# A change to a kernel

A Trainium2 kernel in raw Bass. Each change is traced through the code before it is run; then its result is given, and at the end why.

## The inputs

From the reference program:

~~~python
kernel_name = 'mk_metaformer_d1_conv_nchw128_348d61'
_drawn_inputs = setup_inputs
def setup_inputs(seed: int = 0):
    np.random.seed(seed)
    _w = jnp.asarray
    def _rec_inputs():
        import jax
        import jax.numpy as jnp
        _gk = jax.random.key(seed)
        x = -0.000125 + 0.9999 * jax.random.normal(jax.random.fold_in(_gk, 1), (16, 128, 128, 128), jnp.float32)
        return x
    x = _rec_inputs()
    def _L0_conv_setup():
        import jax, jax.numpy as jnp
        import numpy as np
        HEADS = 4
        DIM_HEAD = 32
        DIM = 128
        HIDDEN = HEADS * DIM_HEAD
        key = jax.random.key(seed)
        k1, k2, k3, k4 = jax.random.split(key, 4)
        b, c, h, w = (16, DIM, 128, 128)
        x = jax.random.normal(k1, (b, c, h, w), dtype=jnp.float32)
        w_qkv = jax.random.normal(k2, (HIDDEN * 3, DIM), dtype=jnp.float32) * (1.0 / np.sqrt(DIM))
        w_out = jax.random.normal(k3, (DIM, HIDDEN), dtype=jnp.float32) * (1.0 / np.sqrt(HIDDEN))
        b_out = jax.random.normal(k4, (DIM,), dtype=jnp.float32) * 0.01
        g = jnp.ones((DIM,), dtype=jnp.float32)
        return {'x': x, 'w_qkv': w_qkv, 'w_out': w_out, 'b_out': b_out, 'g': g}
    _L0_conv_all = _L0_conv_setup()
    _L0_conv_in = {k: v for k, v in _L0_conv_all.items() if k in ('w_qkv', 'w_out', 'b_out', 'g', )}
    del _L0_conv_all
    def _L0_ffn_setup():
        import jax, jax.numpy as jnp
        import numpy as np
        BN_EPS = 1e-05
        key = jax.random.key(seed)
        k1, k2, k3 = jax.random.split(key, 3)
        B, T, I, H = (64, 2048, 128, 128)
        x = jax.random.normal(k1, (B, T, I), dtype=jnp.float32)
        W = jax.random.normal(k2, (H, I), dtype=jnp.float32) * (1.0 / np.sqrt(I))
        V = jnp.linalg.qr(jax.random.normal(k3, (H, H), dtype=jnp.float32))[0]
        gamma = jnp.ones((H,), dtype=jnp.float32)
        beta = jnp.zeros((H,), dtype=jnp.float32)
        return {'x': x, 'W': W, 'V': V, 'gamma': gamma, 'beta': beta}
    _L0_ffn_all = _L0_ffn_setup()
    _L0_ffn_in = {k: v for k, v in _L0_ffn_all.items() if k in ('W', 'V', 'gamma', 'beta', )}
    del _L0_ffn_all
    return {
        "x": x,
        "L0_conv_w_qkv": _L0_conv_in["w_qkv"],
        "L0_conv_w_out": _L0_conv_in["w_out"],
        "L0_conv_b_out": _L0_conv_in["b_out"],
        "L0_conv_g": _L0_conv_in["g"],
        "L0_ffn_W": _L0_ffn_in["W"],
        "L0_ffn_V": _L0_ffn_in["V"],
        "L0_ffn_gamma": _L0_ffn_in["gamma"],
        "L0_ffn_beta": _L0_ffn_in["beta"],
    }
def setup_inputs(seed=0):
    import zlib
    import numpy as np
    out = dict(_drawn_inputs(seed))
    spreads = {'L0_conv_g': (1.0, 0.2), 'L0_ffn_gamma': (1.0, 0.6), 'L0_ffn_beta': (0.0, 0.556)}
    factors = {'L0_conv_w_qkv': 8.0, 'L0_conv_w_out': 8.0}
    for name, (base, spread) in spreads.items():
        noise = np.random.default_rng([zlib.crc32(name.encode()), seed]).standard_normal(out[name].shape)
        drawn = base * np.exp(spread * noise) if base else spread * noise
        out[name] = jnp.asarray(drawn.astype(out[name].dtype))
    for name, factor in factors.items():
        out[name] = (out[name] * factor).astype(out[name].dtype)
    return out
~~~

## The kernel

This version passes the check below. Parts that the changes do not touch are left out, as marked.

~~~python
import numpy as np
import concourse.bass as bass
from concourse import mybir
from contextlib import ExitStack
F32 = mybir.dt.float32
I32 = mybir.dt.int32
ALU = mybir.AluOpType
ACT = mybir.ActivationFunctionType
AX = mybir.AxisListType.X
C = 128
HEADS = 4
DH = C // HEADS
CH = 512
TL = CH // 128
SEG = 1024
SG = 4
ST = CH // SG
# ... lines 18 to 27 left out
def build(nc, x, w_qkv, w_out, b_out, g, W, V, gamma, beta, out):
    B, _, N = x.shape
    NC = N // CH
    J = N // SEG
    NB = SEG // T
    COLS = B * J
    CC = COLS // 2
    XP = 1
    IPM = SEG // ST
    TOK = B * N
    assert J % SG == 0 and IPM % 4 == 0 and ST % T == 0 and SG % XP == 0 and NB % 2 == 0 and CC * GS <= 512
    assert WARM <= NG // 2
    assert B % 2 == 0 and ST == 2 * T and NB % 4 == 0
    assert WARM % 2 == 0 and CC % Q == 0 and CC == C and C == 4 * Q and XP == 1
# ... lines 42 to 47 stand in the diff
            return ctx.enter_context(nc.semaphore(name))
        def sb(name, shape, dt=F32, stack=ctx):
            return stack.enter_context(nc.sbuf_tensor(name, shape, dt))
        bank = [ctx.enter_context(nc.psum_tensor(f"bank{i}", [C, 512], F32)) for i in range(8)]
        ident = sb("ident", [C, C])
        VT = sb("VT", [C, C])
        WzT = sb("WzT", [C, C])
        zbias = sb("zbias", [C, 1])
        r_all = sb("r_all", [C, TOK // C])
        r_t = [sb(f"r_t{p}", [C, COLS // Q, T]) for p in range(2)]
        y = [sb(f"y{c}", [C, RING, GS, CC]) for c in range(2)]
        y_start = [sb(f"y_start{c}", [C, CC]) for c in range(2)]
        n_sweeps = sb("n_sweeps", [1, 1], I32)
        w_in, ident_ok = sem("w_in"), sem("ident_ok")
# ... lines 62 to 71 stand in the diff
            sem(s) for s in ("img_init", "img_rz", "gs_sb", "gT_ps", "gT_sb", "ctx_ps", "ctx_sb", "m_ps", "m_sb"))
        x2_in = [sem(f"x2_in{i}") for i in range(4)]
        q_in = [sem(f"q_in{i}") for i in range(4)]
        o_ps, o_sq, o_sum, o_var, o_rstd, o_nrm, on_ps, x1_sb, x1T_ps, s_bn, s_mv, s_var, s_rstd, gram_ps, s_kept, thT_sb = (
            sem(s) for s in ("o_ps", "o_sq", "o_sum", "o_var", "o_rstd", "o_nrm", "on_ps", "x1_sb", "x1T_ps", "s_bn", "s_mv", "s_var",
                             "s_rstd", "gram_ps", "s_kept", "thT_sb"))
        W_mid, qkv_mid = sem("W_mid"), sem("qkv_mid")
        x1_st = [sem(f"x1_st{i}") for i in range(4)]
        r_perm, rT_ps, rT_sb, r_st = (sem(s) for s in ("r_perm", "rT_ps", "rT_sb", "r_st"))
        bn_c, bn_ps, bn_var, bn_veps, bn_rstd, bn_w, bn_wps, bn_done = (
            sem(s) for s in ("bn_c", "bn_ps", "bn_var", "bn_veps", "bn_rstd", "bn_w", "bn_wps", "bn_done"))
        settled = {e.engine: sem(f"settled_{n}") for n, e in (("sp", nc.sync), ("pool", nc.gpsimd), ("dve", nc.vector))}
        r_in = [sem(f"r_in{p}") for p in range(2)]
        x1_in = [[sem(f"x1_in{c}{p}") for p in range(2)] for c in range(2)]
        out_st = [[sem(f"out_st{c}{p}") for p in range(2)] for c in range(2)]
        start_ok = [sem(f"start_ok{c}") for c in range(2)]
        r_wide = [sem(f"r_wide{c}") for c in range(2)]
        th_ok = [sem(f"th_ok{c}") for c in range(2)]
        z_done = [sem(f"z_done{c}") for c in range(2)]
        pre_ps = [sem(f"pre_ps{c}") for c in range(2)]
        y_sb = [sem(f"y_sb{c}") for c in range(2)]
        slot_free = [sem(f"slot_free{c}") for c in range(2)]
        a = ExitStack()
        def sa(name, shape, dt=F32):
            return sb(name, shape, dt, a)
# ... lines 97 to 103 left out
        WoT = sa("WoT", [C, C])
        bias_rows = sa("bias_rows", [C, C])
        WT = sa("WT", [C, C])
        head_mask = sa("head_mask", [C, C])
        tmp = sa("tmp", [C, C])
        small = sa("small", [C, 16])
        cert_row = sa("cert_row", [1, 4])
        minus_half = sa("minus_half", [C, TL])
        veps = sa("veps", [C, 3, TL])
        zeros = sa("zeros", [C, 2 * (C + 1)])
        rP = sa("rP", [C, 2, IPM, CC])
        rT = sa("rT", [C, 2, SEG])
        cov = sa("cov", [C, C + 1])
        Wz = sa("Wz", [C, C])
# ... lines 118 to 127 stand in the diff
        alpha = sa("alpha", [C, 4])
        Gs = sa("Gs", [C, C])
        GT = sa("GT", [C, C])
        ctxT = sa("ctxT", [C, C])
        MT = sa("MT", [C, C])
        ek = sa("ek", [C, 2, CH])
        ekT = sa("ekT", [C, 2, CH])
        q_mx = sa("q_mx", [C, TL * HEADS])
        qs = sa("qs", [C, 4, CH])
        q_sum = sa("q_sum", [C, TL * HEADS])
        q_inv = sa("q_inv", [C, 2, TL * HEADS])
        qhT = sa("qhT", [C, 2, CH])
        q_image = sa("q_image", [C, N])
        x2in = sa("x2in", [C, 4, CH])
        qin = sa("qin", [C, 4, CH])
        sq = sa("sq", [C, 2, CH])
        ssq = sa("ssq", [C, 2, TL])
        orstd = sa("orstd", [C, 2, TL])
        onT = sa("onT", [C, 2, CH])
        s6 = sa("s6", [C, TL, 6])
        smv = sa("smv", [C, 2, TL, 2])
        srstd = sa("srstd", [C, 2, TL])
        thT = sa("thT", [C, 2, TL, C + 1])
# ... lines 151 to 157 stand in the diff
        class Step:
            def __init__(self, b, s, k=None, last=B):
                self.b, self.s, self.k, self.last = b, s, k, last
            def has(self, lag):
                if not isinstance(self.b, int):
                    assert 2 * NC + self.s >= lag
                    return True
                n, end = self.b * NC + self.s - lag, (B if lag < NC else self.last) * NC
                if self.k is not None:
                    assert (0 <= n) == (0 <= n + NC - 1 - self.s) and (n < end) == (n + NC - 1 - self.s < end)
                return 0 <= n < end
            def upto(self, lag):
                return self.b * NC + (0 if self.k is None else self.k * 4) + self.s - lag + 1
            def slot(self, lag, ring):
                return (self.s - lag) % ring
            def in_slot(self, lag, ring):
                return self.b * (NC // ring) + (0 if self.k is None else self.k * (4 // ring)) + (self.s - lag) // ring + 1
# ... lines 175 to 183 left out
            def has(self, lag):
                if self.k is not None:
                    assert lag <= self.s < self.s + NC - HEAD
                return 0 <= self.s - lag < NC
# ... lines 188 to 210 left out
        r_banks = [[bank[3], bank[4]], [bank[6], bank[7]]]
# ... lines 212 to 222 left out
        z_b = [[bank[1], bank[2]], [bank[3], bank[4]]]
        r_b = [[bank[5], bank[0]], [bank[6], bank[7]]]
# ... lines 225 to 233 left out
        def scan_dma(sp):
# ... lines 235 to 240 left out
            with sp.Fori(0, sweeps) as w:
                start, turns = w * SWEEP + WARM, w * (NB // 2)
                def loads_r(blk, p, used):
                    if used is not None:
                        for c in range(2):
                            sp.wait_ge(th_ok[c], used)
                            settle(sp)
                    load_r(blk, p)
                def reload(c, blk, p, stored):
                    sp.wait_ge(out_st[c][p], stored * 16 * (B // 2))
                    settle(sp)
                    load_x1(sp, c, blk, p)
                def store(c, p, until, lo, hi, n, between=None):
                    sp.wait_ge(slot_free[c], w * SWEEP + RING + until)
                    settle(sp)
# ... lines 256 to 289 left out
                for p in range(2):
                    sp.wait_ge(out_st[0][p], (turns + NB // 2) * 16 * (B // 2))
                    settle(sp)
                    sp.wait_ge(out_st[1][p], ((late_stored + NB // 2 + 1) if p == 0 else (turns + NB // 2)) * 16 * (B // 2))
                    settle(sp)
# ... lines 295 to 344 left out
        def scan_vector(dve):
            def block_steps(group, p, loaded, first, ahead, skip=0):
                n = NG - skip
                def widen(g, c):
# ... lines 349 to 353 left out
                    dve.transpose(r_b[c][g % 2][:], r_t[q][:, c * (CC // Q):(c + 1) * (CC // Q), h * GS:(h + 1) * GS]
                                  .rearrange("p i u -> p u i").unsqueeze(3).to_broadcast([C, GS, CC // Q, Q])).then_inc(r_wide[c], 1)
                def scale(g, c):
# ... lines 357 to 365 left out
                    dve.tensor_tensor(th_t[c][:, g % 2], x1_t[c][tile][:, :, h * GS:(h + 1) * GS].rearrange("p q u -> p u q"),
                                      r_b[c][g % 2][:].rearrange("p (u q) -> p u q", u=GS), ALU.mult).then_inc(th_ok[c], 1)
                def turn(g, c):
# ... lines 369 to 372 left out
                    scale(g, c)
# ... lines 374 to 417 left out
        def _(sp):
# ... lines 419 to 425 left out
            sp.dma_start(b_rows[:], b_out.partition_broadcast(C)).then_inc(w_in, 16)
# ... lines 427 to 429 left out
            def load_a1(b, c):
                sp.dma_start(xin[:, c % 4, :].rearrange("c (s n) -> c s n", n=ST), chunk(b, c)).then_inc(x_in[c % 4], 16)
            def load_x2(b, c):
                sp.dma_start(x2in[:, c % 4, :].rearrange("c (s n) -> c s n", n=ST), chunk(b, c)).then_inc(x2_in[c % 4], 16)
            def load_q(c):
                sp.dma_start(qin[:, c % 4, :], q_image[:, c * CH:(c + 1) * CH]).then_inc(q_in[c % 4], 16)
            def store_x1(half, b, c):
                cols = bass.ds(b * J + (SG * (c // IPM) - half * CC), SG)
                src = x1o[:, c % 4, :].rearrange("c (s n) -> c s n", n=ST)
                blk, done = c % IPM * 2, x1_st[c % 4]
                if half == 0:
                    for k in range(2):
                        sp.dma_start(x1_s[0][blk + k, :, cols, :], src[:, :, k * T:(k + 1) * T]).then_inc(done, 16)
                    sp.sem_inc(done, 16)
                else:
                    sp.dma_start(x1_s[1][blk, :, cols, T // 2:T], src[:, :, 0:T // 2]).then_inc(done, 16)
                    sp.dma_start(x1_s[1][blk + 1, :, cols, :], src[:, :, T // 2:T // 2 + T]).then_inc(done, 16)
                    sp.dma_start(x1_s[1][(blk + 2) % NB, :, cols, 0:T // 2], src[:, :, T // 2 + T:ST]).then_inc(done, 16)
            def of(b, s):
                return (b + s // NC, s % NC)
# ... lines 450 to 458 stand in the diff
                        if S.has(A2):
# ... lines 460 to 471 stand in the diff
            with sp.Fori(2, B // 2 + 1) as b:
                image(b, NC, (0, 0))
            image(B // 2 + 1, NC, (0, 1))
            with sp.Fori(B // 2 + 2, B - 1) as b:
                image(b, NC, (1, 1))
            image(B - 1, NC, (1, 1))
            image(B, NC, (1, 1))
            image(B + 1, TAIL, (1, 1))
            for u in range(4):
                sp.wait_ge(x1_st[u], B * (NC // 4) * 48)
            sp.wait_ge(gram_ps, B * NC)
            load_x1(sp, 0, NB - 1, 1)
            load_x1(sp, 1, 0, 0)
# ... lines 485 to 487 left out
        def _(pe):
# ... lines 489 to 492 left out
            for i, s in enumerate(srcs):
                pe.transpose(bank[1][:, i * C:(i + 1) * C], s, ident[:]).then_inc(wT_ps, 1)
            pe.wait_ge(W_mid, 1)
            for i, s in enumerate([W_in[:], V_in[:]]):
                pe.transpose(bank[2][:, i * C:(i + 1) * C], s, ident[:]).then_inc(wT_ps, 1)
            pe.wait_ge(wT_sb, 6)
            pe.matmul(bank[3][:, 0:C], VT[:], VT[:], start=True, stop=True).then_inc(wT_ps, 1)
            pe.wait_ge(cert, 1)
            pe.transpose(bank[3][0:1, C:2 * C], small[:, 0:1], ident[:]).then_inc(wT_ps, 1)
            pe.matmul(bank[0][:, 0:2 * (C + 1)], zeros[:, 0:C], zeros[:], start=True, stop=False, skip_group_check=True)
            pe.wait_ge(setup, 1)
            def tile(t):
                return slice(t * C, (t + 1) * C)
            def step(S):
                if S.has(0):
                    pe.wait_ge(x_in[S.slot(0, 4)], 16 * S.in_slot(0, 4))
                    if S.has(1):
                        pe.wait_ge(xT_sb, S.upto(1))
                    for t in range(TL):
                        i = pe.transpose(xT_b[:, tile(t)], xin[:, S.slot(0, 4), tile(t)], ident[:])
                    i.then_inc(xT_ps, 1)
                if S.has(A2):
                    pe.wait_ge(q_in[S.slot(A2, 4)], 16 * S.in_slot(A2, 4))
                    if S.at(D):
                        pe.wait_ge(m_sb, S.b)
                    if S.has(A2 + 1):
                        pe.wait_ge(o_nrm, S.upto(A2 + 1))
                    for t in range(TL):
                        i = pe.matmul(o_b[:, tile(t)], qin[:, S.slot(A2, 4), tile(t)], MT[:], start=True, stop=True)
                    i.then_inc(o_ps, 1)
                if S.has(A2 + 1):
                    pe.wait_ge(o_nrm, S.upto(A2 + 1))
                    if S.has(5):
                        pe.wait_ge(qh_sb, S.upto(5))
                    for t in range(TL):
                        i = pe.transpose(oq_b[:, tile(t)], onT[:, S.slot(A2 + 1, 2), tile(t)], ident[:])
# ... lines 529 to 545 stand in the diff
                    if S.has(3):
                        pe.wait_ge(ek_sb, S.upto(3))
                    pe.matmul(k_b[:], WkT[:], xh[:, S.slot(2, 2), :], start=True, stop=True).then_inc(k_ps, 1)
                    if S.has(3):
                        pe.wait_ge(q_sub, S.upto(3))
                    if S.at(4):
                        pe.wait_ge(gT_sb, S.b)
                    if S.at(5):
                        pe.wait_ge(ctx_sb, S.b)
                    if S.at(6):
                        pe.wait_ge(m_sb, S.b)
                    for t in range(TL):
                        i = pe.matmul(q_b[:, tile(t)], xh[:, S.slot(2, 2), tile(t)], WqT[:], start=True, stop=True)
# ... lines 559 to 564 stand in the diff
                        i = pe.transpose(oq_b[:, tile(t)], qhT[:, S.slot(4, 2), tile(t)], ident[:])
                    i.then_inc(qh_ps, 1)
                if S.has(A2 + 2):
                    pe.wait_ge(x1_sb, S.upto(A2 + 2))
                    if S.has(A2 + 3):
                        pe.wait_ge(thT_sb, S.upto(A2 + 3))
                    for t in range(TL):
                        i = pe.transpose(x1T_b[:, tile(t)], x1o[:, S.slot(A2 + 2, 4), tile(t)], ident[:])
                    i.then_inc(x1T_ps, 1)
                if S.has(A2 + 4):
                    pe.wait_ge(thT_sb, S.upto(A2 + 4))
                    if S.has(3):
                        pe.wait_ge(g_res, S.upto(3))
                    if S.at(3):
                        pe.wait_ge(gs_sb, S.b)
                    for t in range(TL):
# ... lines 581 to 593 stand in the diff
                    if S.s == 3:
                        pe.wait_ge(gs_sb, S.b)
                        pe.transpose(q_b[:, 0:C], Gs[:], ident[:]).then_inc(gT_ps, 1)
                    elif S.s == 4:
                        pe.wait_ge(gT_sb, S.b)
                        pe.matmul(q_b[:, 0:C], WvT[:], GT[:], start=True, stop=True).then_inc(ctx_ps, 1)
                    else:
                        pe.wait_ge(ctx_sb, S.b)
                        pe.matmul(q_b[:, 0:C], ctxT[:], WoT[:], start=True, stop=True).then_inc(m_ps, 1)
            def tail(S):
                if S.has(0):
                    pe.wait_ge(q_in[S.slot(0, 4)], 16 * S.in_slot(0, 4))
                    if S.k is None and S.s < 2:
                        pe.wait_ge(m_sb, B)
                        pe.wait_ge(o_nrm, (B - 1) * NC)
                        pe.wait_ge(ek_sb, B * NC)
# ... lines 610 to 614 left out
                if S.has(2):
                    pe.wait_ge(o_nrm, S.upto(2))
                    pe.wait_ge(x1_sb, S.upto(3))
                    if S.k is None and S.s == 2:
                        pe.wait_ge(qh_sb, B * NC)
                    for t in range(TL):
                        i = pe.transpose(oq_b[:, tile(t)], onT[:, S.slot(2, 2), tile(t)], ident[:])
                    i.then_inc(on_ps, 1)
                if S.has(3):
# ... lines 624 to 628 left out
                    for t in range(TL):
                        i = pe.transpose(x1T_t[S.slot(3, 2)][:, tile(t)], x1o[:, S.slot(3, 4), tile(t)], ident[:])
# ... lines 631 to 638 left out
            for half in range(2):
                pe.wait_ge(r_perm, half + 1)
                for i in range(IPM):
                    t = pe.transpose(r_banks[half][i // 4][:, i % 4 * C:(i % 4 + 1) * C], rP[:, half, i, :], ident[:])
                    if i % 4 == 3:
                        t.then_inc(rT_ps, 1)
            pe.wait_ge(bn_c, 1)
            pe.matmul(bank[1][:, 0:C + 1], WT[:], cov[:], start=True, stop=True).then_inc(bn_ps, 1)
            pe.wait_ge(bn_w, 1)
            pe.transpose(bank[2][:, 0:C], Wz[:], ident[:]).then_inc(bn_wps, 1)
            pe.wait_ge(bn_done, 1)
            scan_tensor(pe)
        @block.scalar
        def _(act):
            act.wait_ge(wT_ps, 6)
            for i, d in enumerate([WqT[:], WkT[:], WvT[:], WoT[:]]):
                act.copy(d, bank[1][:, i * C:(i + 1) * C]).then_inc(wT_sb, 1)
# ... lines 656 to 666 stand in the diff
                if S.has(A2):
                    act.wait_ge(o_ps, S.upto(A2))
                    if S.has(A2 + 2):
                        act.wait_ge(o_sum, S.upto(A2 + 2))
                    act.activation(sq[:, S.slot(A2, 2), :], o_b[:], ACT.Square).then_inc(o_sq, 1)
                if S.has(3):
                    act.wait_ge(q_sub, S.upto(3))
                    act.activation(qs[:, S.slot(3, 4), :], qs[:, S.slot(3, 4), :], ACT.Exp).then_inc(q_exp, 1)
                if S.has(A2 + 3):
                    p = S.slot(A2 + 3, 2)
                    act.wait_ge(s_rstd, S.upto(A2 + 3))
                    if S.has(A2 + 5):
                        act.wait_ge(gram_ps, S.upto(A2 + 5))
                    for t in range(TL):
                        i = act.activation(thT[:, p, t, 0:C], x1T_b[:, t * C:(t + 1) * C], ACT.Copy, scale=srstd[:, p, t:t + 1])
# ... lines 682 to 695 stand in the diff
                    if S.has(A2 + 2):
                        act.wait_ge(on_ps, S.upto(A2 + 2))
                    for t in range(TL):
                        i = act.activation(onT[:, p, t * C:(t + 1) * C], o_b[:, t * C:(t + 1) * C], ACT.Copy,
                                           scale=orstd[:, p, t:t + 1])
                    i.then_inc(o_nrm, 1)
                if S.has(2):
                    act.wait_ge(k_max, S.upto(2))
                    if S.has(4):
                        act.wait_ge(ekT_ps, S.upto(4))
                    p = S.slot(2, 2)
                    act.activation(ek[:, p, :], k_b[:], ACT.Exp, bias=nmax[:, p:p + 1]).then_inc(ek_sb, 1)
                if S.has(4):
                    act.wait_ge(qh_ps, S.upto(4))
                    if S.has(4 + NC):
                        act.wait_ge(q_in[S.slot(4 + A2, 4)], 16 * S.in_slot(4 + NC, 4))
                    act.copy(q_image[:, bass.ds(S.in_image(4) * CH, CH)], oq_b[:]).then_inc(qh_sb, 1)
                if S.has(2):
                    if S.has(6):
                        act.wait_ge(g_res, S.upto(6))
                    a4, p = S.slot(2, 4), S.slot(2, 2)
                    act.activation(alpha[:, a4:a4 + 1], nmax[:, 1 - p:2 - p], ACT.Exp, bias=nmax[:, p:p + 1], scale=-1.0).then_inc(al_sb, 1)
            def tail(S):
                if S.has(5):
# ... lines 720 to 722 left out
                    for t in range(TL):
                        i = act.activation(thT[:, p, t, 0:C], x1T_t[p][:, t * C:(t + 1) * C], ACT.Copy, scale=srstd[:, p, t:t + 1])
# ... lines 725 to 730 left out
                if S.has(1):
# ... lines 732 to 734 left out
                    for t in range(TL):
                        i = act.activation(onT[:, p, t * C:(t + 1) * C], o_t[p][:, t * C:(t + 1) * C], ACT.Copy,
                                           scale=orstd[:, p, t:t + 1])
                    i.then_inc(o_nrm, 1)
            images(act, step, tail)
            for half in range(2):
                for i in range(2):
                    act.wait_ge(rT_ps, 2 * half + i + 1)
                    act.copy(rT[:, half, i * 512:(i + 1) * 512], r_banks[half][i][:]).then_inc(rT_sb, 1)
# ... lines 744 to 747 left out
        def _(pool):
            pool.memset(minus_half[:], -0.5)
            pool.memset(ident[:], 0.0).then_inc(setup_pool, 1)
            pool.wait_ge(setup_pool, 1)
            pool.affine_select(out=ident[:], in_=ident[:], compare_op=ALU.not_equal, fill=1.0, base=0,
                               pattern=[[-1, C]], channel_multiplier=1).then_inc(ident_ok, 1)
            def step(S):
                if S.has(A2 + 3):
                    p = S.slot(A2 + 3, 2)
                    pool.wait_ge(s_mv, S.upto(A2 + 3))
                    if S.has(A2 + 4):
                        pool.wait_ge(s_rstd, S.upto(A2 + 4))
                    settle(pool)
                    pool.tensor_scalar(veps[:, 2, :], smv[:, p, :, 1], 1e-5, None, ALU.add).then_inc(s_var, 1)
                    if S.has(A2 + 5):
                        pool.wait_ge(thT_sb, S.upto(A2 + 5))
# ... lines 764 to 769 stand in the diff
                        pool.wait_ge(qh_ps, S.upto(6))
                    pool.tensor_tensor(qhT[:, S.slot(4, 2), :].rearrange("q (h d) -> q h d", d=DH),
                                       qs[:, S.slot(4, 4), :].rearrange("q (h d) -> q h d", d=DH),
                                       q_inv[:, S.slot(4, 2), :].unsqueeze(2).to_broadcast([C, TL * HEADS, DH]),
                                       ALU.mult).then_inc(q_nrm, 1)
                if S.has(A2):
                    p = S.slot(A2, 2)
                    pool.wait_ge(o_sum, S.upto(A2))
                    if S.has(A2 + 1):
                        pool.wait_ge(o_rstd, S.upto(A2 + 1))
                    settle(pool)
                    pool.tensor_scalar(veps[:, 1, :], ssq[:, p, :], 1.0 / C, 1e-5, ALU.mult, ALU.add).then_inc(o_var, 1)
                    if S.has(A2 + 2):
# ... lines 783 to 796 stand in the diff
                if S.has(0):
                    p = S.slot(0, 2)
                    pool.wait_ge(x_mv, S.upto(0))
                    if S.has(1):
# ... lines 801 to 810 stand in the diff
                    pool.wait_ge(s_mv, S.upto(4))
                    pool.wait_ge(s_rstd, S.upto(5))
                    settle(pool)
                    pool.tensor_scalar(veps[:, 2, :], smv[:, p, :, 1], 1e-5, None, ALU.add).then_inc(s_var, 1)
                    pool.wait_ge(thT_sb, S.upto(6))
                    pool.wait_ge(s_kept, S.upto(6))
                    pool.wait_ge(s_var, S.upto(4))
                    pool.tensor_tensor(srstd[:, p, :], veps[:, 2, :], minus_half[:], ALU.pow).then_inc(s_rstd, 1)
                if S.has(0):
                    p = S.slot(0, 2)
                    pool.wait_ge(o_sum, S.upto(0))
                    pool.wait_ge(o_rstd, S.upto(1))
                    settle(pool)
                    pool.tensor_scalar(veps[:, 1, :], ssq[:, p, :], 1.0 / C, 1e-5, ALU.mult, ALU.add).then_inc(o_var, 1)
                    pool.wait_ge(o_nrm, S.upto(2))
                    pool.wait_ge(o_var, S.upto(0))
                    pool.tensor_tensor(orstd[:, p, :], veps[:, 1, :], minus_half[:], ALU.pow).then_inc(o_rstd, 1)
# ... lines 828 to 833 left out
            pool.wait_ge(bn_veps, 1)
            pool.tensor_tensor(small[:, 10:11], small[:, 13:14], minus_half[:, 0:1], ALU.pow).then_inc(bn_rstd, 1)
            pool.wait_ge(bn_done, 1)
            scan_pool(pool)
        @block.vector
        def _(dve):
            step_n = [0]
            def chain(ins):
                step_n[0] += 1
                ins.then_inc(dve_chain, 1)
                dve.wait_ge(dve_chain, step_n[0])
            chain(dve.memset(head_mask[:], 0.0))
            for h in range(HEADS):
# ... lines 847 to 854 stand in the diff
            dve.tensor_tensor(wqkv_in[:], wqkv_in[:], w_mean[:].unsqueeze(2).to_broadcast([C, 3, C]), ALU.subtract).then_inc(qkv_mid, 1)
            chain(dve.tensor_reduce(small[:, 3:4], b_rows[:], AX, ALU.add))
            chain(dve.tensor_scalar(small[:, 4:5], small[:, 3:4], 1.0 / C, None, ALU.mult))
            chain(dve.tensor_scalar(bias_rows[:], b_rows[:], small[:, 4:5], 1.0 / HEADS, ALU.subtract, ALU.mult))
            chain(dve.tensor_reduce(small[:, 14:15], W_in[:], AX, ALU.add))
            chain(dve.tensor_scalar(small[:, 15:16], small[:, 14:15], 1.0 / C, None, ALU.mult))
            dve.tensor_scalar(W_in[:], W_in[:], small[:, 15:16], None, ALU.subtract).then_inc(W_mid, 1)
            dve.wait_ge(W_mid, 1)
            dve.wait_ge(wT_sb, 6)
            chain(dve.tensor_reduce(small[:, 1:2], WoT[:], AX, ALU.add))
            chain(dve.tensor_scalar(small[:, 2:3], small[:, 1:2], 1.0 / C, None, ALU.mult))
            chain(dve.tensor_scalar(WoT[:], WoT[:], small[:, 2:3], None, ALU.subtract))
            dve.wait_ge(wT_ps, 7)
            dve.tensor_reduce(small[:, 0:1], bank[3][:, 0:C], AX, ALU.add, apply_absolute_value=True).then_inc(cert, 1)
            dve.wait_ge(wT_ps, 8)
            chain(dve.tensor_reduce(cert_row[:, 0:1], bank[3][0:1, C:2 * C], AX, ALU.max))
            chain(dve.tensor_scalar(cert_row[:, 1:2], cert_row[:, 0:1], CONTRACT, None, ALU.is_le))
            dve.tensor_scalar(n_sweeps[:], cert_row[:, 1:2], float(1 - J), float(J), ALU.mult, ALU.add).then_inc(setup, 1)
            def step(S):
                if S.has(0):
                    dve.wait_ge(xT_ps, S.upto(0))
                    if S.has(1):
                        dve.wait_ge(x_mv, S.upto(1))
                    for t in range(TL):
                        i = dve.bn_stats(bn6[:, t, :], xT_b[:, t * C:(t + 1) * C])
                    i.then_inc(x_bn, 1)
                if S.at(5):
                    dve.wait_ge(ctx_ps, S.b)
                    dve.tensor_tensor(ctxT[:], q_b[:, 0:C], head_mask[:], ALU.mult).then_inc(ctx_sb, 1)
# ... lines 884 to 888 left out
                if S.has(A2 + 1):
                    u = S.slot(A2 + 1, 4)
                    dve.wait_ge(on_ps, S.upto(A2 + 1))
                    dve.wait_ge(x2_in[u], 16 * S.in_slot(A2 + 1, 4))
                    if S.has(A2 + 5):
                        dve.wait_ge(x1T_ps, S.upto(A2 + 5))
                        dve.wait_ge(x1_st[u], 48 * S.in_slot(A2 + 5, 4))
                    dve.scalar_tensor_tensor(x1o[:, u, :], oq_b[:], cols_in[:, 2:3], x2in[:, u, :], ALU.mult, ALU.add).then_inc(x1_sb, 1)
# ... lines 897 to 902 left out
                if S.has(0):
                    p = S.slot(0, 2)
                    if S.has(2):
                        dve.wait_ge(x_var, S.upto(2))
                    dve.wait_ge(x_bn, S.upto(0))
                    settle(dve)
                    for t in range(TL):
                        i = dve.bn_aggr(mv[:, p, t, :], bn6[:, t, :])
                    i.then_inc(x_mv, 1)
                if S.at(3):
                    dve.wait_ge(g_ps, S.b * NC)
                    if S.has(A2 + 5):
                        dve.wait_ge(gram_ps, S.upto(A2 + 5))
# ... lines 916 to 921 stand in the diff
                        dve.wait_ge(g_ps, S.upto(4))
                    if S.has(A2 + 5):
                        dve.wait_ge(gram_ps, S.upto(A2 + 5))
                    if S.at(3):
                        dve.wait_ge(gs_sb, S.b)
                    a4 = S.slot(3, 4)
                    dve.tensor_scalar(G, G, alpha[:, a4:a4 + 1], None, ALU.mult).then_inc(g_res, 1)
                if S.has(2):
                    dve.wait_ge(k_ps, S.upto(2))
                    if S.has(3):
                        dve.wait_ge(k_max, S.upto(3))
                    dve.tensor_reduce(ncmax[:], k_b[:], AX, ALU.max, negate=True).then_inc(kc_max, 1)
                    dve.wait_ge(q_ps, S.upto(2))
# ... lines 935 to 939 left out
                    if S.has(3):
                        dve.wait_ge(al_sb, S.upto(3))
# ... lines 942 to 944 left out
                    dve.wait_ge(kc_max, S.upto(2))
                    dve.tensor_scalar(nmax[:, p:p + 1], ncmax[:], nmax[:, 1 - p:2 - p], None, ALU.min).then_inc(k_max, 1)
# ... lines 947 to 949 left out
                    dve.tensor_tensor(qs[:, S.slot(2, 4), :].rearrange("q (h d) -> q h d", d=DH), qv,
                                      q_mx[:].unsqueeze(2).to_broadcast([C, TL * HEADS, DH]), ALU.subtract).then_inc(q_sub, 1)
# ... lines 952 to 963 left out
                if S.has(A2 + 2):
# ... lines 965 to 968 left out
                    settle(dve)
# ... lines 970 to 972 left out
                if S.has(3):
# ... lines 974 to 976 left out
                    dve.reciprocal(q_inv[:, S.slot(3, 2), :], q_sum[:]).then_inc(q_rec, 1)
            def tail(S):
                if S.has(2):
                    u = S.slot(2, 4)
                    dve.wait_ge(on_ps, S.upto(2))
                    dve.wait_ge(x2_in[u], 16 * S.in_slot(2, 4))
                    dve.wait_ge(x1T_ps, S.upto(6))
                    dve.wait_ge(x1_st[u], 48 * S.in_slot(6, 4))
                    dve.scalar_tensor_tensor(x1o[:, u, :], oq_b[:], cols_in[:, 2:3], x2in[:, u, :], ALU.mult, ALU.add).then_inc(x1_sb, 1)
# ... lines 986 to 990 left out
                if S.has(3):
# ... lines 992 to 999 left out
                    settle(dve)
# ... lines 1001 to 1009 left out
            dve.tensor_scalar(cov[:], gram, 1.0 / TOK, None, ALU.mult).then_inc(bn_c, 1)
            dve.wait_ge(bn_ps, 1)
            chain(dve.tensor_tensor(tmp[:], bank[1][:, 0:C], W_in[:], ALU.mult))
            chain(dve.tensor_reduce(small[:, 6:7], tmp[:], AX, ALU.add))
            chain(dve.tensor_copy(small[:, 7:8], bank[1][:, C:C + 1]))
            chain(dve.tensor_tensor(small[:, 8:9], small[:, 7:8], small[:, 7:8], ALU.mult))
            dve.tensor_tensor(small[:, 9:10], small[:, 6:7], small[:, 8:9], ALU.subtract).then_inc(bn_var, 1)
            dve.wait_ge(bn_rstd, 1)
            chain(dve.tensor_tensor(small[:, 11:12], small[:, 10:11], cols_in[:, 0:1], ALU.mult))
            dve.tensor_scalar(Wz[:], W_in[:], small[:, 11:12], None, ALU.mult).then_inc(bn_w, 1)
            chain(dve.tensor_tensor(small[:, 12:13], small[:, 7:8], small[:, 11:12], ALU.mult))
            chain(dve.tensor_tensor(zbias[:], cols_in[:, 1:2], small[:, 12:13], ALU.subtract))
            dve.wait_ge(bn_wps, 1)
            dve.tensor_copy(WzT[:], bank[2][:, 0:C]).then_inc(bn_done, 1)
            scan_vector(dve)
_INS = ["x", "L0_conv_w_qkv", "L0_conv_w_out", "L0_conv_g", "L0_conv_b_out", "L0_ffn_W", "L0_ffn_V", "L0_ffn_gamma", "L0_ffn_beta"]
def program(nc, shapes):
    t = {n: nc.dram_tensor(f"in_{n}", s, F32, kind="ExternalInput").ap() for n, s in shapes.items()}
    out = nc.dram_tensor("out", shapes["x"], F32, kind="ExternalOutput").ap()
# ... lines 1029 to 1039 left out
~~~

## The check

Each version is built for the chip and then run in the instruction-level simulator with its race detector on. The run must end, and the outputs must be finite and agree with the reference within bounds. A version can fail by a data race, a semaphore race, a deadlock, NaN or inf, wrong values, a read of memory that it has not written, or a refusal by the build. The simulator fills memory that was never written with NaN and refuses most reads of bytes that still belong to an earlier tile. The race detector takes semaphore waits and drains, with what follows from them, as order. Queue order serves between TensorE's matmuls and transposes, except in the row-tile case below; on another engine it does not order a compute instruction's write after an earlier compute instruction's read, whatever the distance. It also counts as data races, when nothing orders them, two engines on one PSUM bank and 32-partition quadrant, reads included; two matmuls from different row tiles of one tiling mode into one bank and quadrant; and two Pool instructions in which different Q7 cores both read or both write the same 16 partitions, the cores being counted from each operand's start partition. A wait on an engine's compute instruction covers its earlier compute instructions. Most reads of SBUF or PSUM bytes last written under another tensor's name are refused, padding included.

## Change 1, to the kernel above

~~~diff
--- before.py
+++ after.py
@@ -42,6 +42,7 @@
     assert NC > FIRST + 8 and NC % 8 == 0 and B >= 4 and B % 2 == 0
     x1_s = [nc.dram_tensor(f"x1_scratch{c}", (NB, C, CC, T), F32).ap() for c in range(2)]
     r_s = nc.dram_tensor("r_scratch", (NB, Q, COLS // Q, T), F32).ap()
+    row_s = nc.dram_tensor("row_scratch", (2, CH), F32).ap()
     x_v = x.rearrange("b c (m s n) -> b c m s n", s=SG, n=SEG)
     with ExitStack() as ctx:
         def sem(name):
@@ -62,10 +63,12 @@
         wT_ps, cert = sem("wT_ps"), sem("cert")
         wT_sb, setup, setup_pool, dve_chain = (sem(s) for s in ("wT_sb", "setup", "setup_pool", "dve_chain"))
         x_in = [sem(f"x_in{i}") for i in range(4)]
-        xT_ps, x_bn, xT_sb, x_mv, x_var, x_rstd, ln = (
-            sem(s) for s in ("xT_ps", "x_bn", "xT_sb", "x_mv", "x_var", "x_rstd", "ln"))
-        xh_ps, xh_sb, k_ps, kc_max, k_max, al_sb, ek_sb, ekT_ps, ekT_sb, g_res, g_ps = (
-            sem(s) for s in ("xh_ps", "xh_sb", "k_ps", "kc_max", "k_max", "al_sb", "ek_sb", "ekT_ps", "ekT_sb", "g_res", "g_ps"))
+        xT_ps, x_bn, xT_sb, x_mv, x_var, x_rstd, x_std = (
+            sem(s) for s in ("xT_ps", "x_bn", "xT_sb", "x_mv", "x_var", "x_rstd", "x_std"))
+        row_st = [sem(f"row_st{i}") for i in range(2)]
+        row_in = [sem(f"row_in{i}") for i in range(2)]
+        xh_sb, k_ps, kc_max, k_max, al_sb, ek_sb, ekT_ps, ekT_sb, g_res, g_ps = (
+            sem(s) for s in ("xh_sb", "k_ps", "kc_max", "k_max", "al_sb", "ek_sb", "ekT_ps", "ekT_sb", "g_res", "g_ps"))
         q_ps, q_max, q_sub, q_exp, q_tot, q_rec, q_nrm, qh_ps, qh_sb = (
             sem(s) for s in ("q_ps", "q_max", "q_sub", "q_exp", "q_tot", "q_rec", "q_nrm", "qh_ps", "qh_sb"))
         img_init, img_rz, gs_sb, gT_ps, gT_sb, ctx_ps, ctx_sb, m_ps, m_sb = (
@@ -118,10 +121,10 @@
         xin = sa("xin", [C, 4, CH])
         bn6 = sa("bn6", [C, TL, 6])
         mv = sa("mv", [C, 2, TL, 2])
-        rstd = sa("rstd", [C, 2, TL])
+        rstd = sa("rstd", [C, 4, TL])
+        rows = sa("rows", [C, 2, CH])
         w_mean = sa("w_mean", [C, 3])
-        xTs = sa("xTs", [C, 2, CH])
-        xhT = sa("xhT", [C, 4, TL, C + 1])
+        xTs = sa("xTs", [C, 4, TL, C + 1])
         xh = sa("xh", [C, 2, CH])
         nmax = sa("nmax", [C, 2])
         ncmax = sa("ncmax", [C, 1])
@@ -151,7 +154,7 @@
         x1o = sa("x1o", [C, 4, CH])
         gram, G = bank[0][:, 0:C + 1], bank[0][:, C + 1:2 * (C + 1)]
         xT_b, k_b, q_b, o_b, x1T_b = bank[1], bank[2], bank[3], bank[4], bank[5]
-        kx_b, oq_b = bank[6], bank[7]
+        ekT_b, oq_b = bank[6], bank[7]
         o_t, x1T_t = [o_b, k_b], [x1T_b, q_b]
         def settle(eng):
             eng.sem_inc(settled[eng.engine], 1)
@@ -450,9 +453,20 @@
             def image(b, steps, halves):
                 for s in range(steps):
                     S = Step(b, s)
-                    if S.has(-4):
-                        sp.wait_ge(xT_ps, S.upto(0))
-                        load_a1(*of(b, s + 4))
+                    if S.has(1):
+                        row = row_s[S.slot(1, 2)]
+                        sp.wait_ge(x_rstd, S.upto(1))
+                        settle(sp)
+                        if S.has(3):
+                            sp.wait_ge(xh_sb, S.upto(3))
+                            settle(sp)
+                        sp.dma_start(row.rearrange("(t p) -> p t", p=C), rstd[:, S.slot(1, 4), :], allow_slow_non_contiguous=True).then_inc(
+                            row_st[S.slot(1, 2)], 16)
+                    if S.has(-2):
+                        if S.has(2):
+                            sp.wait_ge(xh_sb, S.upto(2))
+                            settle(sp)
+                        load_a1(*of(b, s + 2))
                     if S.has(A2 - 4):
                         sp.wait_ge(qh_sb, S.upto(A2 - 4))
                         settle(sp)
@@ -460,12 +474,16 @@
                             sp.wait_ge(o_ps, S.upto(A2))
                         settle(sp)
                         load_q(of(b, s - A2 + 4)[1])
+                    if S.has(1):
+                        sp.wait_ge(row_st[S.slot(1, 2)], 16 * S.in_slot(1, 2))
+                        settle(sp)
+                        sp.dma_start(rows[:, S.slot(1, 2), :], row.partition_broadcast(C)).then_inc(row_in[S.slot(1, 2)], 16)
                     if S.has(A2 + 1):
                         sp.wait_ge(x1_sb, S.upto(A2 + 1))
                         store_x1(halves[s >= D + 1], *of(b, s - A2 - 1))
                     if S.has(A2 - 3):
                         load_x2(*of(b, s - A2 + 3))
-            for i in range(4):
+            for i in range(2):
                 load_a1(0, i)
             image(0, NC, (0, 0))
             image(1, NC, (0, 0))
@@ -529,17 +547,18 @@
                     i.then_inc(on_ps, 1)
                 if S.has(4):
                     pe.wait_ge(g_res, S.upto(4))
+                    pe.wait_ge(x_std, S.upto(4))
                     pe.wait_ge(ekT_sb, S.upto(4))
                     for t in range(TL):
-                        i = pe.matmul(G, ekT[:, S.slot(4, 2), tile(t)], xhT[:, S.slot(4, 4), t, :], start=False, stop=False,
+                        i = pe.matmul(G, ekT[:, S.slot(4, 2), tile(t)], xTs[:, S.slot(4, 4), t, :], start=False, stop=False,
                                       skip_group_check=True)
                     i.then_inc(g_ps, 1)
                 if S.has(3):
                     pe.wait_ge(ek_sb, S.upto(3))
-                    if S.has(2):
-                        pe.wait_ge(xh_sb, S.upto(2))
-                    for t in range(TL):
-                        i = pe.transpose(kx_b[:, tile(t)], ek[:, S.slot(3, 2), tile(t)], ident[:])
+                    if S.has(4):
+                        pe.wait_ge(ekT_sb, S.upto(4))
+                    for t in range(TL):
+                        i = pe.transpose(ekT_b[:, tile(t)], ek[:, S.slot(3, 2), tile(t)], ident[:])
                     i.then_inc(ekT_ps, 1)
                 if S.has(2):
                     pe.wait_ge(xh_sb, S.upto(2))
@@ -559,6 +578,8 @@
                     i.then_inc(q_ps, 1)
                 if S.has(4):
                     pe.wait_ge(q_nrm, S.upto(4))
+                    if S.has(5):
+                        pe.wait_ge(qh_sb, S.upto(5))
                     if S.has(A2 + 1):
                         pe.wait_ge(x1_sb, S.upto(A2 + 1))
                     for t in range(TL):
@@ -581,13 +602,6 @@
                         i = pe.matmul(gram, thT[:, S.slot(A2 + 4, 2), t, 0:C], thT[:, S.slot(A2 + 4, 2), t, :], start=False, stop=False,
                                       skip_group_check=True)
                     i.then_inc(gram_ps, 1)
-                if S.has(1):
-                    pe.wait_ge(ln, S.upto(1))
-                    if S.has(3):
-                        pe.wait_ge(ekT_sb, S.upto(3))
-                    for t in range(TL):
-                        i = pe.transpose(kx_b[:, tile(t)], xhT[:, S.slot(1, 4), t, 0:C], ident[:])
-                    i.then_inc(xh_ps, 1)
                 if S.at(3) or S.at(4) or S.at(5):
                     if S.has(2):
                         pe.wait_ge(q_sub, S.upto(2))
@@ -656,11 +670,6 @@
             for i, d in enumerate([WT[:], VT[:]]):
                 act.copy(d, bank[2][:, i * C:(i + 1) * C]).then_inc(wT_sb, 1)
             def step(S):
-                if S.has(2):
-                    act.wait_ge(xh_ps, S.upto(2))
-                    if S.has(4):
-                        act.wait_ge(q_ps, S.upto(4))
-                    act.copy(xh[:, S.slot(2, 2), :], kx_b[:]).then_inc(xh_sb, 1)
                 if S.at(4):
                     act.wait_ge(gT_ps, S.b)
                     act.copy(GT[:], q_b[:, 0:C]).then_inc(gT_sb, 1)
@@ -682,14 +691,18 @@
                     i.then_inc(thT_sb, 1)
                 if S.has(0):
                     act.wait_ge(x_bn, S.upto(0))
-                    if S.has(2):
-                        act.wait_ge(ln, S.upto(2))
-                    act.copy(xTs[:, S.slot(0, 2), :], xT_b[:]).then_inc(xT_sb, 1)
+                    if S.has(4):
+                        act.wait_ge(g_ps, S.upto(4))
+                    act.copy(xTs[:, S.slot(0, 4), :, 0:C], xT_b[:].rearrange("n (t c) -> n t c", c=C)).then_inc(xT_sb, 1)
                 if S.has(3):
                     act.wait_ge(ekT_ps, S.upto(3))
                     if S.has(5):
                         act.wait_ge(g_ps, S.upto(5))
-                    act.copy(ekT[:, S.slot(3, 2), :], kx_b[:]).then_inc(ekT_sb, 1)
+                    act.wait_ge(x_rstd, S.upto(3))
+                    for t in range(TL):
+                        i = act.activation(ekT[:, S.slot(3, 2), t * C:(t + 1) * C], ekT_b[:, t * C:(t + 1) * C], ACT.Copy,
+                                           scale=rstd[:, S.slot(3, 4), t:t + 1])
+                    i.then_inc(ekT_sb, 1)
                 if S.has(A2):
                     p = S.slot(A2, 2)
                     act.wait_ge(o_rstd, S.upto(A2))
@@ -764,6 +777,12 @@
                         pool.wait_ge(s_kept, S.upto(A2 + 5))
                     pool.wait_ge(s_var, S.upto(A2 + 3))
                     pool.tensor_tensor(srstd[:, p, :], veps[:, 2, :], minus_half[:], ALU.pow).then_inc(s_rstd, 1)
+                if S.has(2):
+                    pool.wait_ge(x_in[S.slot(2, 4)], 16 * S.in_slot(2, 4))
+                    if S.has(4):
+                        pool.wait_ge(q_ps, S.upto(4))
+                    pool.wait_ge(row_in[S.slot(2, 2)], 16 * S.in_slot(2, 2))
+                    pool.tensor_tensor(xh[:, S.slot(2, 2), :], xin[:, S.slot(2, 4), :], rows[:, S.slot(2, 2), :], ALU.mult).then_inc(xh_sb, 1)
                 if S.has(4):
                     pool.wait_ge(q_rec, S.upto(4))
                     if S.has(6):
@@ -783,14 +802,6 @@
                         pool.wait_ge(o_nrm, S.upto(A2 + 2))
                     pool.wait_ge(o_var, S.upto(A2))
                     pool.tensor_tensor(orstd[:, p, :], veps[:, 1, :], minus_half[:], ALU.pow).then_inc(o_rstd, 1)
-                if S.has(1):
-                    p = S.slot(1, 2)
-                    pool.wait_ge(x_rstd, S.upto(1))
-                    pool.wait_ge(xT_sb, S.upto(1))
-                    if S.has(5):
-                        pool.wait_ge(g_ps, S.upto(5))
-                    pool.tensor_tensor(xhT[:, S.slot(1, 4), :, 0:C], xTs[:, p, :].rearrange("n (t c) -> n t c", c=C),
-                                       rstd[:, p, :].unsqueeze(2).to_broadcast([C, TL, C]), ALU.mult).then_inc(ln, 1)
                 if S.has(A2 + 3):
                     pool.wait_ge(s_rstd, S.upto(A2 + 3))
                     pool.tensor_copy(r_all[:, bass.ds((S.upto(A2 + 3) - 1) * TL, TL)], srstd[:, S.slot(A2 + 3, 2), :]).then_inc(s_kept, 1)
@@ -801,10 +812,10 @@
                         pool.wait_ge(x_rstd, S.upto(1))
                     settle(pool)
                     pool.tensor_scalar(veps[:, 0, :], mv[:, p, :, 1], 1e-6, None, ALU.add).then_inc(x_var, 1)
-                    if S.has(2):
-                        pool.wait_ge(ln, S.upto(2))
+                    if S.has(4):
+                        pool.wait_ge(ekT_sb, S.upto(4))
                     pool.wait_ge(x_var, S.upto(0))
-                    pool.tensor_tensor(rstd[:, p, :], veps[:, 0, :], minus_half[:], ALU.pow).then_inc(x_rstd, 1)
+                    pool.tensor_tensor(rstd[:, S.slot(0, 4), :], veps[:, 0, :], minus_half[:], ALU.pow).then_inc(x_rstd, 1)
             def tail(S):
                 if S.has(4):
                     p = S.slot(4, 2)
@@ -847,8 +858,6 @@
                 dve.memset(head_mask[h * DH:(h + 1) * DH, h * DH:(h + 1) * DH], 1.0)
             dve.memset(zeros[:], 0.0)
             chain(dve.memset(thT[:, :, :, C:C + 1], 1.0))
-            for i in range(4):
-                chain(dve.memset(xhT[:, i, :, C:C + 1], 1.0))
             dve.wait_ge(w_in, 8 * 16)
             chain(dve.tensor_reduce(w_mean[:], wqkv_in[:], AX, ALU.add))
             chain(dve.tensor_scalar(w_mean[:], w_mean[:], 1.0 / C, None, ALU.mult))
@@ -916,6 +925,11 @@
                     dve.reciprocal(small[:, 5:6], G[:, C:C + 1]).then_inc(img_rz, 1)
                     dve.wait_ge(img_rz, S.b)
                     dve.tensor_scalar(Gs[:], G[:, 0:C], small[:, 5:6], DH ** -0.5 / N, ALU.mult, ALU.mult).then_inc(gs_sb, 1)
+                if S.has(1):
+                    dve.wait_ge(x_rstd, S.upto(1))
+                    if S.has(5):
+                        dve.wait_ge(g_ps, S.upto(5))
+                    dve.reciprocal(xTs[:, S.slot(1, 4), :, C], rstd[:, S.slot(1, 4), :]).then_inc(x_std, 1)
                 if S.has(3):
                     dve.wait_ge(al_sb, S.upto(3))
                     if S.has(4):
~~~

### Trace

1. Hunks in order.
   - `row_s` is a new DRAM scratch [2, 512].
   - Semaphores: `ln` and `xh_ps` go; `x_std`, `row_st[2]` and `row_in[2]` come.
   - SBUF: `rstd` goes to 4 slots, `rows` [C,2,512] is new, `xTs` becomes [C,4,4,129], `xhT` goes. Bank 6 is renamed `ekT_b`.
   - SP: the row store, the row broadcast, and `load_a1` two steps ahead instead of four.
   - PE: G takes `xTs` and waits `x_std`; the ekT transpose waits `ekT_sb(4)`; qh gains `qh_sb(5)`; the xh transposes go.
   - ACT: the xh copy goes, the `xTs` copy waits `g_ps(4)`, and ekT is scaled by rstd.
   - Pool: xh = xin*rows is added, xhT goes, the rstd write waits `ekT_sb(4)`.
   - DVE: the ones memset of xhT goes; the reciprocal into `xTs` column C comes.

2. Algebra. Formerly G summed ek * [x*rstd, 1]. Now it sums (ek*rstd) * [x, 1/rstd], which is the same, and column C gives the sum of ek up to rounding. Scaling G by `alpha` still covers that column. The row store places rstd[p,t] at t*128+p, and `xT_b[:, tile(t)]` puts column t*128+p on partition p, so `rows` matches the columns of `xin`.

3. xin ring. SP preloads chunks 0 and 1, and step 0 loads 2. Step 2 loads chunk 4 into slot 0 after `xh_sb >= 1`, so Pool has read chunk 0. Has PE read it too? Pool's chunk 0 product follows row_in, x_rstd, x_mv, x_bn and xT_ps. That closes it. At step 20 chunk 22 enters slot 2 after chunk 18's product. Pool waits 16*in_slot(2,4), which is 16*5 for chunk 18, and the increments of chunk 22 begin only after `xh_sb`, so no later increment can meet that wait. The last load is chunk B*NC-1, where `has(-2)` turns false.

4. Row path for chunk n. SP step n+1 waits `x_rstd >= n+1` and, for reuse of the DRAM slot, `xh_sb >= n-1`, which is chunk n-2. The broadcast follows `row_st[n%2] >= 16*(n//2+1)`, so DRAM is written before it is read. Its write to rows slot n%2 is after chunk n-2's product. Pool waits `row_in` with the same arithmetic. For the last chunk, b = B and s = 0 still gives `has(1)`; Pool ends at s = 1.

5. rstd ring of 4. Pool writes chunk n over n-4. ACT's read is closed by `ekT_sb(4)`. DVE's reciprocal of n-4 ran in DVE step n-3, before the `x_mv` of chunk n that Pool awaits. SP's DMA read of n-4 completed before row_in, which Pool awaited for that chunk's product. All three readers are ordered.

6. xTs ring of 4. ACT step s writes slot s%4 after `g_ps(4)`, chunk s-4. DVE step s writes column C of chunk s-1 after `g_ps(5)`, chunk s-5, the same slot. The bytes of the two writers are disjoint. PE reads after `x_std(4)` and `ekT_sb(4)`; the latter is a later ACT instruction than the copy. Column C is always written before the first G read, so dropping the ones memset leaves no NaN.

7. xh ring of 2. Pool overwrites chunk s-4 after `q_ps(4)`; the k matmul is earlier on PE and thereby covered. PE's k and q matmuls wait `xh_sb(2)`. The Pool operands are all SBUF, so they are legal for that engine.

8. Waits lost: PE's `xh_sb` used to imply ACT's whole step s-1.
   - k_b has `ek_sb(3)`. q_b has `q_sub(3)` and, at its special steps, `gT_sb`, `ctx_sb` and `m_sb`. o_b has `o_nrm(A2+1)`, x1T_b has `thT_sb(A2+3)`.
   - Bank 6: `ekT_sb(4)` says ACT has read chunk s-4 before chunk s-3's transpose.
   - Bank 7: without xh_sb, could the qh transpose hit ACT's copy of chunk s-5 while no A2 work exists? The added `pe.wait_ge(qh_sb, S.upto(5))` answers no.

9. Waits lost on ACT (`xh_ps`, `ln`, `q_ps`): ek has `ekT_ps(4)`, ekT `g_ps(5)`, thT `gram_ps(A2+5)`, onT `on_ps(A2+2)`, alpha `g_res(6)`. On Pool, `g_ps(5)` and `xT_sb(1)` served xhT only; qhT has `qh_ps(6)`, orstd `o_nrm(A2+2)`. DVE used to learn of Pool's step s-1 through `q_ps(2)`. It still does, since PE awaits Pool's xh of step s. SP's lost `xT_ps` wait guarded xin alone; store_x1 and load_x2 follow `x1_sb`, load_q follows `o_ps`.

10. Deadlock, taking step s. Pool's xh of chunk s-2 needs SP step s-1. That needs x_rstd of s-2 (Pool step s-2), xh of s-3 (Pool step s-1) and the early o_ps of PE step s-1. PE step s before its k matmul needs ACT step s-1, DVE step s-1 and loads from SP step s-2 or earlier. ACT's xTs copy needs `g_ps(4)` of PE step s, which comes before k and needs chunk s-4's ekT, from ACT step s-1, with its `g_res` and `x_std`, from DVE step s-1 or earlier. DVE's reciprocal needs Pool step s-1, whose rstd write needs ekT of s-5, ACT step s-2. The Pool items before xh await s_mv(A2+3); the DVE lines that produce it are partly left out, but the printed tail makes it one lag earlier. Start-up: steps 0 and 1 make rstd 0 without any xh, and SP step 1 starts row 0. No cycle appears.

11. Bank sharing. Bank 1 is read by DVE, then by ACT after `x_bn`. In the image steps bank 6 passes only between PE and ACT. PE already awaited every `ekT_sb` through its G matmuls before `r_banks` reuses it.

12. Space and rules. Per partition, `xTs` plus `rows` take 8256+4096 bytes, exactly what `xTs` plus `xhT` took; rstd adds 32. Three semaphores are added net. The ekT scale is a [C,1] pointer as for thT, and the 3-D views stay inside their rows. `allow_slow_non_contiguous` cannot be judged from the printed lines. The row store emits about 512 four-byte descriptors, slow but far below the 65,535 per engine that the Trainium skill gives on its DMA page.

13. Weighing. No unclosed access was found. The riskiest new access is Pool overwriting `rstd` while three other users read it, closed by `pool.wait_ge(ekT_sb, S.upto(4))` with x_mv and row_in. Next is bank 7, closed by the added qh_sb wait. What remains is the unprinted lines and the builder's view of the strided store. The forecast is a pass.

Verdict before the run: it passes the check (chance of passing: 84 in 100).

### Result

The version passed the check. It also gave the right result on a Trainium2 chip.

## Why change 1 passed

A near version failed with a data race:

~~~text
PsumBankConflict: PSUM bank conflict (core 0): PE WRITE(bank7) and the earlier Activation READ(bank7) both use PSUM bank 7, partitions 0-31, and nothing orders them: the earlier instruction is Activation instruction #27 and engine PE is only synchronized with Activation instructions through #26.
Prior Instruction I-11712 : ACT TensorCopy wait:S[qh_ps]>=1 out=[dt.float32@q_image_set:[[16384, 128], [1, 512]]] in=[dt.float32@bank7_set:[[512, 128], [1, 512]]]  update:S[qh_sb]++1
[cut]
~~~

From that version to this one:

~~~diff
--- before.py
+++ after.py
@@ -457,6 +457,8 @@
                         row = row_s[S.slot(1, 2)]
                         sp.wait_ge(x_rstd, S.upto(1))
+                        settle(sp)
                         if S.has(3):
                             sp.wait_ge(xh_sb, S.upto(3))
+                            settle(sp)
                         sp.dma_start(row.rearrange("(t p) -> p t", p=C), rstd[:, S.slot(1, 4), :], allow_slow_non_contiguous=True).then_inc(
                             row_st[S.slot(1, 2)], 16)
@@ -464,4 +466,5 @@
                         if S.has(2):
                             sp.wait_ge(xh_sb, S.upto(2))
+                            settle(sp)
                         load_a1(*of(b, s + 2))
                     if S.has(A2 - 4):
@@ -474,4 +477,5 @@
                     if S.has(1):
                         sp.wait_ge(row_st[S.slot(1, 2)], 16 * S.in_slot(1, 2))
+                        settle(sp)
                         sp.dma_start(rows[:, S.slot(1, 2), :], row.partition_broadcast(C)).then_inc(row_in[S.slot(1, 2)], 16)
                     if S.has(A2 + 1):
@@ -575,4 +579,6 @@
                 if S.has(4):
                     pe.wait_ge(q_nrm, S.upto(4))
+                    if S.has(5):
+                        pe.wait_ge(qh_sb, S.upto(5))
                     if S.has(A2 + 1):
                         pe.wait_ge(x1_sb, S.upto(A2 + 1))
~~~

The easiest place to break was bank 7, shared through `oq_b`. At step s, ACT's `q_image` copy drains chunk s-5 in its step s-1. PE then transposes chunk s-4 into the same bank.

Before the change, the xh copy opened ACT's step s, so PE's `xh_sb` wait covered all of ACT's step s-1. Now Pool increments `xh_sb` and that cover is gone. PE's `ek_sb` and `ekT_sb` waits stop at ACT instructions issued before the `q_image` copy. Outside special steps such as `S.at(4)`, where PE's `gT_sb` wait reaches into ACT's step s, only the new `pe.wait_ge(qh_sb, S.upto(5))` covers it until A2 work starts. From then on, the `onT` transposes carry the same wait.

The near version lacks that line. Its message names ACT's read with `wait:S[qh_ps]>=1` and `S[qh_sb]++1`, which is chunk 0's copy. PE was synchronized through #26, likely the `ek` activation issued just before #27. The PE instruction is cut from the message; it is likely chunk 1's `qhT` transpose at step 5.

The deciding rule, that two engines on one bank and quadrant need an order, stands in the message and in the Trainium skill's PSUM page. The near version also lacks four `settle(sp)` lines, and the message says nothing of those.

The trace in hindsight. The forecast was right. Step 8 decided it: it asked whether the qh transpose could hit ACT's copy of chunk s-5 and closed that with the added `qh_sb` wait. Recounted: 8256+4096 bytes on both sides, 32 more for `rstd`, three net semaphores, and 16*5 for chunk 18.

Step 13 put `rstd` ahead of bank 7; the near run shows a failure only at bank 7. No step examined the added `settle(sp)` lines.

Step 10 rested partly on left-out DVE lines for `s_mv`, and step 12 left `allow_slow_non_contiguous` open. The pass settles both for this build and simulator run, and the chip gave the right result.

To carry over. When a semaphore's increment moves from one engine to another, list what each of its waits implied about the old engine's other instructions. For every PSUM bank shared with that engine, find the wait that now covers its last read.
